# A change to a kernel

A Trainium2 kernel in Tile. Each change is traced through the code before it is run; then its result is given, and at the end why.

## The inputs

From the reference program:

~~~python
kernel_name = 'mk_decoder_postln_d2_seqx_r4_07ccd0'
~~~

The reference program's inputs, by name, type and shape:

~~~text
x: float32 [16, 128, 256]
ctx_1024: float32 [16, 128, 256]
mask_Bx1x1xS2_if1: int32 [16, 1, 1, 128]
L0_attn_c_attn_w: float32 [768, 256]
L0_attn_c_attn_b: float32 [768]
L0_attn_q2l_w: float32 [32, 16]
L0_attn_q2l_b: float32 [32]
L0_attn_kv2l_w: float32 [32, 16]
L0_attn_kv2l_b: float32 [32]
L0_attn_l2o_w: float32 [16, 32]
L0_attn_l2o_b: float32 [16]
L0_attn_wqk_w: float32 [32, 32]
L0_attn_wqk_b: float32 [32]
L0_attn_cproj_w: float32 [256, 256]
L0_attn_cproj_b: float32 [256]
L0_xattn_Wq: float32 [256, 256]
L0_xattn_bq: float32 [256]
L0_xattn_Wk: float32 [256, 256]
L0_xattn_bk: float32 [256]
L0_xattn_Wv: float32 [256, 256]
L0_xattn_bv: float32 [256]
L0_xattn_ln_gamma: float32 [256]
L0_xattn_ln_beta: float32 [256]
L0_ffn_w_gate: float32 [704, 256]
L0_ffn_w_up: float32 [704, 256]
L0_ffn_w_down: float32 [256, 704]
L1_attn_w_attn: float32 [512, 256]
L1_attn_b_attn: float32 [512]
L1_attn_w_k2: float32 [256, 256]
L1_attn_b_k2: float32 [256]
L1_attn_w_proj: float32 [256, 256]
L1_attn_b_proj: float32 [256]
L1_xattn_Wq: float32 [256, 256]
L1_xattn_bq: float32 [256]
L1_xattn_Wk: float32 [256, 256]
L1_xattn_bk: float32 [256]
L1_xattn_Wv: float32 [256, 256]
L1_xattn_bv: float32 [256]
L1_xattn_Wo: float32 [256, 256]
L1_xattn_bo: float32 [256]
L1_xattn_W1: float32 [256, 1024]
L1_xattn_b1: float32 [1024]
L1_xattn_W2: float32 [1024, 256]
L1_xattn_b2: float32 [256]
L1_xattn_g1: float32 [256]
L1_xattn_be1: float32 [256]
L1_xattn_g2: float32 [256]
L1_xattn_be2: float32 [256]
L1_ffn_weight: float32 [256, 256]
L1_ffn_bias: float32 [256]
~~~

## The kernel

This version passes the check below. Parts that the changes do not touch are left out, as marked.

~~~python
from contextlib import ExitStack
import concourse.bass as bass
import concourse.tile as tile
from concourse import mybir
from concourse._compat import with_exitstack
F32 = mybir.dt.float32
BF16 = mybir.dt.bfloat16
I32 = mybir.dt.int32
U32 = mybir.dt.uint32
AF = mybir.ActivationFunctionType
ALU = mybir.AluOpType
AX = mybir.AxisListType
B, T, D, H, HD, LAT = 16, 128, 256, 16, 16, 32
P = 128
NS = 6
W3 = 3 * 4
VW = HD + 1
FF = 704
NFC = 6
HID = 1024
EPS = 1e-5
COLS = [
# ... lines 23 to 25 left out
ROWS = [
# ... lines 27 to 29 left out
NADD = 3 * 512 + 2 * H * VW + D
BIASES = [
# ... lines 32 to 36 left out
NB = 896 + H * VW + D
def _places(parts):
    at, out = 0, {}
    for name, n in parts:
        out[name] = slice(at, at + n)
        at += n
    return out, at
COL, NCOL = _places(COLS)
ROW, NROW = _places(ROWS)
ARRAYS = [
# ... lines 47 to 58 left out
class Clock:
    def __init__(self):
        self.free = dict(PE=0.0, V=0.0, S=0.0, GP=0.0, Q=1.0)
        self.wrote, self.read = {}, {}
        self.mode = self.table = None
        self.last = 0.0
        self.kept = set()
        self.fresh = {}
    def wait(self, out, ins):
        begin = max(self.free["PE"], self.read.get(self.key(out), ("", 0.0))[1] + 0.06)
        return max((self.wrote.get(self.key(i), ("", 0.0))[1] + 0.06 for i in ins), default=0.0) - begin
    @staticmethod
    def key(ap):
        t = getattr(ap, "tensor", None)
        return getattr(t, "name", None) if t is not None else getattr(ap, "name", None)
    def run(self, eng, out, ins, cost, after=0.0):
        at = self.free[eng]
        k = self.key(out)
        for by, when in (self.wrote.get(k, (eng, 0.0)), self.read.get(k, (eng, 0.0))):
# ... lines 78 to 86 left out
        self.last = max(self.last, end + after)
    def load(self, out, size, small=False):
        self.free["Q"] += size * P / (0.28e6 if not small else 0.1e6)
        self.wrote[self.key(out)] = ("Q", self.free["Q"] + 2.0)
    def ends(self, ap):
        return float("inf") if self.key(ap) in self.kept else self.done(ap)
    def done(self, ap):
        return max(t.get(self.key(ap), ("", 0.0))[1] for t in (self.wrote, self.read))
def _cols(ap):
    n = 1
    for s in ap.shape[1:]:
        n *= s
    return n
class Timed:
    def __init__(self, clock, name, engine):
        self._c, self._n, self._e = clock, name, engine
        self.engine = engine.engine
        self.filler = None
    def fill(self, out, ins):
        bank = self._c.fresh.pop(Clock.key(out), None)
        if bank is None or self.filler is None:
            return
        lhsT, rhs = self.filler
        cost = 512 / 2400.0 * 1.04
        for _ in range(int(0.7 * self._c.wait(out, ins) / cost)):
            self._c.run("PE", bank, (), cost, 0.17)
            self._e.matmul(bank, lhsT=lhsT, rhs=rhs, start=True, stop=True)
    def _cost(self, op, out, ins, silu=False):
        n = max([_cols(out)] + [_cols(i) for i in ins])
        if self._n == "PE":
# ... lines 117 to 129 left out
        if self._n == "S":
            cost = 0.175 + n * 0.00081 + 0.09 * columns
            if op == "activation":
                table = "silu" if silu else "exp"
                if table != self._c.table:
                    cost += 1.28
                    self._c.table = table
            return cost, 0.0
        if self._n == "V":
            if op == "reciprocal":
                return 0.16 + n * 0.0062, 0.0
            if any("ps" in str(Clock.key(i)) for i in ins) or op in ("tensor_reduce", "bn_stats"):
                return 0.15 + n / 960.0, 0.0
            if op in ("tensor_scalar", "tensor_copy") and not columns:
# ... lines 144 to 150 left out
    def __getattr__(self, op):
        f = getattr(self._e, op)
        def call(*args, **kw):
            aps = [v for v in list(args) + list(kw.values()) if hasattr(v, "dtype") and hasattr(v, "shape")]
            if self._n == "PE":
                self.fill(aps[0], aps[1:])
            cost, after = self._cost(op, aps[0], aps[1:], AF.Silu in args)
            self._c.run(self._n, aps[0], aps[1:], cost, after)
            return f(*args, **kw)
        return call
@with_exitstack
def decoder_kernel(ctx: ExitStack, tc: tile.TileContext, a: dict, out: bass.AP):
    nc = tc.nc
    clock = Clock()
    V, S, PE, GP = (
        Timed(clock, n, e) for n, e in (("V", nc.vector), ("S", nc.scalar), ("PE", nc.tensor), ("GP", nc.gpsimd))
    )
    const = ctx.enter_context(tc.tile_pool(name="const", bufs=1))
    own = ctx.enter_context(tc.tile_pool(name="own", bufs=1))
    wk = ctx.enter_context(tc.tile_pool(name="wk", bufs=2))
    sm = ctx.enter_context(tc.tile_pool(name="sm", bufs=4))
    ps_s = ctx.enter_context(tc.tile_pool(name="ps_s", bufs=1, space=bass.MemoryType.PSUM))
    ps_p = ctx.enter_context(tc.tile_pool(name="ps_p", bufs=4, space=bass.MemoryType.PSUM))
    turns = {}
    def turn(name, n):
        turns[name] = turns.get(name, -1) + 1
        return turns[name] % n
    rings = {}
    size = {}
    opened = []
    def ring(pool, tag, bufs, shape, dtype, name):
        t = pool.tile(shape, dtype, tag=tag, name=name, bufs=bufs)
        held = rings.setdefault(tag, [])
        size[tag] = bufs
        opened.append(t)
        clock.kept.add(clock.key(t))
        if len(held) >= bufs:
            old = min(held, key=clock.ends)
            held.remove(old)
            clock.read[Clock.key(t)] = ("", clock.done(old))
        held.append(t)
        return t
    def mine(s, tag, shape, name, dtype=F32):
        return ring(own, f"{tag}{s}", 1, shape, dtype, name)
    w = {}
    def load(name, queue, shape=None, src=None):
        w[name] = const.tile(list(shape or a[name].shape), F32, tag=name, name=name)
        queue.dma_start(out=w[name], in_=a[name] if src is None else src)
        clock.load(w[name], 4 * _cols(w[name]))
    def load_heads(name, at=0, n=H, queue=nc.sync):
        if name not in w:
            w[name] = const.tile([P, 2, a[name].shape[2] // 2], F32, tag=name, name=name)
        src = a[name][:, :, 32 * at : 32 * (at + n)].rearrange("p k (h d) -> p k h d", d=32)
        for kc in range(2):
            queue.dma_start(
                out=w[name][:, kc, HD * at : HD * (at + n)].rearrange("p (h d) -> p h d", d=HD),
                in_=src[:, kc, :, :HD],
            )
            clock.load(w[name], 4 * HD * n, True)
    incoming = {}
    def load_input(b):
        s = b % NS
        t = mine(s, f"x{turn(f'x{s}', 2)}_", [P, 2, P], f"xT_in_{b}")
        nc.sync.dma_start(out=t, in_=a["xT"][:, :, b * T : (b + 1) * T])
        if b < 3:
            clock.load(t, 8 * P)
        else:
            arrives(t)
        incoming[b] = t
    def arrives(t):
        clock.wrote[clock.key(t)] = ("Q", max(clock.free["PE"], clock.free["Q"]) + 2.5)
    def raw(pool, tag, shape, src, queue, **kw):
        t = pool.tile(list(shape), F32, tag=tag, name=f"raw_{tag}", **kw)
        queue.dma_start(out=t, in_=src)
        clock.load(t, 4 * _cols(t))
        return t
    ctx.enter_context(tc.manual_schedule(engines={PE.engine, V.engine, S.engine, GP.engine, nc.sync.engine}))
    load("cols", nc.scalar)
    load("w_qkv", nc.sync, (P, 2, 2 * D), a["w_qkv"][:, :, : 2 * D])
    for name in ("w_q2l", "w_q2l_p"):
        load(name, nc.scalar)
    load_input(0)
    for name in ("cosT", "sinT", "w_kv2l", "w_kv2l_p", "w_wqk"):
        load(name, nc.sync)
    raw_v = raw(wk, "e", (P, 2, D), a["w_qkv"][:, :, 2 * D :], nc.scalar, bufs=4)
    brow = own.tile([P, NB - 896], F32, tag="A3", name="brow")
    GP.memset(brow, 0.0)
    for g in range(4):
        n = 512 if g < 3 else NB - 896
        nc.scalar.dma_start(
            out=brow[32 * g : 32 * g + 3, :n], in_=a["rows"][:, 512 * g : 512 * g + n].partition_broadcast(3)
        )
    clock.load(brow, 4 * 512 * 12 // P, True)
    raw_l2o = raw(own, "C3", (P, 4 * VW), a["w_l2o"], nc.sync)
    load_input(1)
    raws = {"w_gate": [], "w_up": []}
    for name, at, tag, n in (
        ("w_gate", 0, "e", 2), ("w_gate", 2, "A", 2), ("w_gate", 4, "B", 2),
        ("w_up", 0, "C", 2), ("w_up", 2, "D", 2), ("w_up", 4, "t2", 2),
    ):
        src = a[name][:, at : at + n, :]
        if tag in ("e", "t2"):
            t = raw(wk, tag, (P, n, D), src, nc.sync, bufs=4 if tag == "e" else 3)
        else:
            t = raw(own, f"{tag}{NS - 1}", (P, n, D), src, nc.sync)
        raws[name] += [(t, i, at + i) for i in range(0, n, 2)]
        if at == 0 and name == "w_gate":
            load_input(2)
    load("w_cproj", nc.sync)
    for name in ("w_x0kv", "w_x0q", "blk"):
        load(name, nc.sync)
    cols = w["cols"]
    def col(name, i=0):
        s = COL[name].start + i
        return cols[:, s : s + 1]
    def row(name):
        at = ROW[name]
        return rows[:, at.start - NADD : at.stop - NADD]
    ident = const.tile([P, P], F32, tag="ident", name="ident")
    GP.memset(ident, 0.0)
    GP.affine_select(
        out=ident, in_=ident, compare_op=ALU.not_equal, fill=1.0, base=0, pattern=[[-1, P]], channel_multiplier=1
    )
    unit = const.tile([P, 32], F32, tag="unit", name="unit")
    V.tensor_reduce(unit, ident.rearrange("p (r i) -> p i r", i=32), AX.X, ALU.add)
    later = const.tile([P, 2], F32, tag="later", name="later")
    V.tensor_scalar(later[:, 0:1], unit[:, 0:1], 1.0, None, ALU.subtract)
    V.tensor_tensor(later[:, 1:2], later[:, 0:1], unit[:, 1:2], ALU.add)
    group = const.tile([P, 4], F32, tag="group", name="group")
    V.tensor_reduce(group, ident.rearrange("p (g i) -> p g i", i=32)[:, :, :3], AX.X, ALU.add)
    sel = const.tile([P, 4, P], BF16, tag="sel", name="sel")
    V.tensor_copy(sel, group.unsqueeze(2).to_broadcast([P, 4, P]))
    b1 = COL["b1"].start
    starts = {"qkv": 0, "x0q": COL["x0q"].start, "b1": b1, "b1b": b1 + 4}
    starts.update({(n, o): COL[n].start + o for n in ("a1q", "a1k2", "x1k") for o in range(2)})
    wides = {}
    for i, name in enumerate(starts):
        if i % 2 == 0:
            pair = own.tile([P, 2, P], F32, tag=("v", "y", "yT", "x0_", "x1_")[i // 2] + str(NS - 1), name="wide")
        wides[name] = pair[:, i % 2, :]
    def widen(name):
        at = starts[name]
        columns = cols[:, at : at + 8 : 2] if isinstance(name, tuple) else cols[:, at : at + 4]
        GP.tensor_copy(
            wides[name].rearrange("p (g i) -> p g i", i=32), columns.unsqueeze(2).to_broadcast([P, 4, 32])
        )
    widen("qkv")
    ones3 = const.tile([P, P], BF16, tag="ones3", name="ones3")
    GP.memset(ones3, 1.0)
    ident_b = const.tile([P, P], BF16, tag="ident_b", name="ident_b")
    GP.tensor_copy(ident_b, ident)
    wqk_b = const.tile([P, 1], F32, tag="wqk_b", name="wqk_b")
    GP.tensor_scalar(wqk_b, col("wqk"), LAT**-0.5, None, ALU.mult)
    causal = const.tile([P, 5, 64], BF16, tag="causal", name="causal")
    for i in range(0, 5, 2):
        n = min(2, 5 - i)
        cm = wk.tile([P, 2, 64], F32, tag="bd", name="cm", bufs=1)
# ... lines 308 to 314 left out
    maxima = [const.tile([P, 4, 32], BF16, tag=f"maxima{i}", name=f"maxima{i}") for i in range(2)]
# ... lines 316 to 318 left out
    half = const.tile([P, 1], F32, tag="half", name="half")
    GP.memset(half, -0.5)
    pick = const.tile([P, 4], BF16, tag="pick", name="pick")
    pick_f = const.tile([P, 4], F32, tag="pick_f", name="pick_f")
    V.tensor_reduce(pick_f, unit[:, :W3].rearrange("p (i c) -> p c i", c=4), AX.X, ALU.add)
    V.tensor_copy(pick, pick_f)
    terms = const.tile([P, 1], F32, tag="terms", name="terms")
    V.tensor_scalar(terms, unit[:, 0:1], -998244352.0, None, ALU.mult)
    for i, term in ((1, -1753088.0), (2, -2560.0)):
        V.scalar_tensor_tensor(terms, unit[:, i : i + 1], term, terms, ALU.mult, ALU.add)
    parity, parity_half = (const.tile([P, 2], F32, tag=n, name=n) for n in ("parity", "parity_half"))
    for o in range(2):
        V.tensor_reduce(
            parity[:, o : o + 1], ident.rearrange("p (g o d) -> p o g d", o=2, d=HD)[:, o], AX.XY, ALU.add
        )
    dense = [const.tile([P, P], F32, tag=f"dense{o}", name=f"dense{o}") for o in range(2)]
# ... lines 335 to 342 left out
    strict = const.tile([P, P], F32, tag="strict", name="strict")
# ... lines 344 to 348 left out
    rows = const.tile([P, NROW - NADD], F32, tag="rows", name="rows")
    nc.gpsimd.dma_start(out=rows, in_=a["rows"][:, NADD:].partition_broadcast(P))
    clock.load(rows, 4 * (NROW - NADD))
    l2o = own.tile([P, H * VW], F32, tag="B3", name="l2o")
    nc.gpsimd.dma_start(out=l2o, in_=a["rows"][:, ROW["l2o"]].partition_broadcast(P))
    clock.load(l2o, 4 * H * VW)
    def psum(pool, tag, shape, name, dtype=F32):
        t = ring(pool, tag, 4, [P, 512], F32, "ps_" + name)
        clock.fresh[Clock.key(t)] = t[:, :]
        if dtype != F32:
            t = t.bitcast(dtype)
        n = 1
        for s in shape:
            n *= s
        v = t[:, :n]
        if len(shape) == 2:
            v = v.rearrange("p (a b) -> p a b", b=shape[1])
        elif len(shape) == 3:
            v = v.rearrange("p (a b c) -> p a b c", b=shape[1], c=shape[2])
        return v
    def bank(shape, name, dtype=F32):
        return psum(ps_p, "p", shape, name, dtype)
    def work(tag, bufs, shape, name, dtype=F32):
        return ring(wk, tag, bufs, shape, dtype, name)
    now = []
    def small(n, tag, name):
        return ring(sm, f"{tag}{now[-1].s}", 1, [P, n], F32, name)
    def three_terms(dst, src, n):
        left = src
        for i in range(2):
            t = work("silu", 1, [P, n], "term", BF16)
            S.copy(t, left)
            to = dst if i == 1 else work("fC", 1, [P, n], "left")
            V.scalar_tensor_tensor(to, t, later[:, i : i + 1], left, ALU.mult, ALU.add)
            left = to
    bts = [
        (at, const.tile([P, n], BF16, tag=f"bt{at}", name=f"bt{at}"))
        for at, n in ((0, P), (P, 3 * P), (4 * P, 3 * P), (7 * P, NB - 7 * P))
    ]
    def bt(at, n):
        first, t = [i for i in bts if i[0] <= at][-1]
        return t[:, at - first : at - first + n]
    def bias_block(p, name, spread):
        if spread:
            for o in range(2):
                PE.matmul(p, lhsT=wides[name, o], rhs=dense[o], start=(o == 0), stop=(o == 1))
        else:
            PE.matmul(p, lhsT=wides[name], rhs=ident, start=True, stop=True)
    def bias_blocks(*blocks):
        at, n = blocks[0][0], len(blocks)
        p = bank((n, P), f"bias_{at}")
        for i, (_, name, spread) in enumerate(blocks):
            bias_block(p[:, i, :], name, spread)
        t = work("t2", 3, [P, n * P], f"bias_{at}")
        S.copy(t, p)
        three_terms(bt(at, n * P), t, n * P)
    bias_blocks((0, "qkv", False))
    PE.filler = (ident_b, ones3.unsqueeze(1).to_broadcast([P, 4, P]))
    place = {name: (g, c, n) for name, g, c, n in BIASES}
    three_terms(bt(896, NB - 896), brow, NB - 896)
    g, c, n = place["a1p"]
    twice = bt(c, n)[32 * g : 32 * g + 32, :]
    GP.tensor_scalar(twice, twice, 2.0, None, ALU.mult)
    bl = const.tile([P, H * VW], BF16, tag="bl", name="bl")
    def bias_row(p, name, waits=()):
        PE.fill(p, waits)
        if name == "l2o":
            g, src = 0, bl
        else:
            g, c, n = place[name]
            src = bt(c, n)
        PE.matmul(p, lhsT=sel[:, g, :], rhs=src, start=True, stop=False)
    def moments(h, name):
        yield "V", h
        st = small(6, "bnst", f"st_{name}")
        V.bn_stats(st, h)
        mv = small(2, "bnmv", f"mv_{name}")
        V.bn_aggr(mv, st)
        yield "GP", mv
        t = small(3, "rstd", f"rstd_{name}")
        GP.tensor_scalar(t[:, 0:1], mv[:, 1:2], EPS, None, ALU.add)
        r = t[:, 1:2]
        GP.tensor_tensor(r, t[:, 0:1], half, ALU.pow)
        return mv[:, 0:1], r, t[:, 2:3]
    def layernorm(dst, h, name):
        m, r, mr = yield from moments(h, name)
        GP.tensor_scalar(mr, m, r, -1.0, ALU.mult, ALU.mult)
        yield "S", mr, h
        S.activation(dst, h, AF.Identity, bias=mr, scale=r)
    def layernorm_affine(dst, h, g, shift, name):
        m, r, _ = yield from moments(h, name)
        yield "V", m
        V.scalar_tensor_tensor(h, h, m, row(g), ALU.subtract, ALU.mult)
        yield "V", r, shift, h
        V.scalar_tensor_tensor(dst, h, r, shift, ALU.mult, ALU.add)
    xs = {}
    def new_x(b, s, name):
        k = turn(f"x{s}", 2)
        return mine(s, f"x{k}_", [P, D], f"x_{name}_{b}")
    def transposed(src, n_chunks, dst, name):
        yield "PE", "p", src
        t = bank((n_chunks, P), f"tr_{name}")
        for i in range(n_chunks):
            PE.transpose(t[:, i, :], src[:, i * P : (i + 1) * P], ident)
        yield "S", t
        S.copy(dst, t)
    def project(p, weight, rhs, bias):
        PE.fill(p, [rhs])
        g, c, n = place[bias]
        PE.matmul(p, lhsT=bt(c, P), rhs=sel[:, g : g + n // P, :], start=True, stop=False)
        for c in range(p.shape[1]):
            for kc in range(2):
                PE.matmul(
                    p[:, c, :], lhsT=weight[:, kc, c * P : (c + 1) * P], rhs=rhs[:, kc, :], start=False,
                    stop=(kc == 1 and c == p.shape[1] - 1),
                )
    def product(p, lhsT, weight, name):
        bias_row(p, name, [lhsT])
        n = lhsT.shape[1]
        for c in range(n):
            PE.matmul(p, lhsT=lhsT[:, c, :], rhs=weight[:, c, :], start=False, stop=(c == n - 1))
    def by_groups(ss, lhsT, rhs, start, stop):
        for c in range(4):
            for r in range(4):
                PE.matmul(ss[:, r, c, :], lhsT=lhsT(r, c), rhs=rhs(r, c), start=start, stop=stop and c == 3)
    def quad(name):
        t = ring(ps_s, "s", 1, [P, 4, 512], F32, "ps_" + name)
        clock.fresh[Clock.key(t)] = t[:, 0, :]
        return t.rearrange("p r (c n) -> p r c n", n=P)
    def by_parity(dst, p):
        for o in range(2):
            S.activation(dst[:, 2 * o : 2 * o + 2, :], p, AF.Identity, scale=parity[:, o : o + 1])
    def attention(b, s, q, k, v, masked, name):
        nq = q.shape[1]
        pairs = nq == 2
        rs = [slice(32 * r, 32 * r + 32) for r in range(4)]
        def begin(ss, transposed_):
            for g in range(4 if masked is None else 0):
                for r in range(4):
                    at = 96 + 32 * (r - g)
                    PE.matmul(
                        ss[rs[g], r, :, :], lhsT=ident_b[rs[r], rs[r]],
                        rhs=causal[rs[r], at : at + P].unsqueeze(1).to_broadcast([32, 4, P]), start=True, stop=False,
                    )
            for r in range(4):
                if masked is not None:
                    m = masked[32 * r : 32 * r + 3, :]
                    o = ones3[32 * r : 32 * r + 3, :]
                    PE.matmul(
                        ss[:, r], lhsT=m if transposed_ else o,
                        rhs=(o if transposed_ else m).unsqueeze(1).to_broadcast([3, 4, P]), start=True, stop=False,
                    )
        yield "PE", "quad", "mx", q, k
        ss = quad(f"s_{name}")
        begin(ss, False)
        by_groups(ss, lambda r, c: q[rs[r], c % nq, :], lambda r, c: k[rs[r], c, :], False, True)
        yield "V", ss
        nm = small(16, "nm", f"nm_{name}")
        V.tensor_reduce(nm, ss.rearrange("p r c n -> p (r c) n"), AX.X, ALU.max, negate=True)
        nm = nm.rearrange("p (r c) -> p r c", c=4)
        mx = spare.pop(0)
        left = small(16, "left", f"left_{name}").rearrange("p (r c) -> p r c", c=4)
        V.tensor_copy(mx[:, :, 0:4], nm)
        V.tensor_tensor(left, nm, mx[:, :, 0:4], ALU.subtract)
        V.tensor_copy(mx[:, :, 4:8], left)
        V.tensor_tensor(mx[:, :, 8:12], left, mx[:, :, 4:8], ALU.subtract)
        yield "PE", "p", mx
        t = bank((P,), f"tm_{name}", BF16)
        PE.transpose(t, mx.rearrange("p r c -> p (r c)"), ident_b)
        release("mx", [mx])
        spare.append(mx)
        yield "S", "mT", t
        mT = work("mT", 2, [P, P], f"mT_{name}", BF16)
        S.copy(mT, t)
        yield "PE", "quad", "e", mT
# ... lines 524 to 528 left out
        for c in range(4):
            for r in range(4):
                PE.matmul(st[:, r, c, :], lhsT=k[rs[r], c, :], rhs=q[rs[r], c % nq, :], start=masked is None, stop=False)
            for r in range(4):
                PE.matmul(
                    st[:, r, c, :], lhsT=pick[w3[r], c : c + 1].to_broadcast([W3, P]), rhs=mT[w3[r], :],
                    start=False, stop=masked is None or c == 3,
                )
        pair = [work("e", 4, [P, 2, 4, P], f"e_{name}_{i}") for i in range(2)]
        for i in range(2):
            yield "S", st, *pair
# ... lines 540 to 556 left out
        release("e", pair)
        yield "S", "t2", yp
        ys = work("t2", 3, [P, 4, P], f"ys_{name}")
        S.copy(ys, yp)
        yield "PE", "p", ys
# ... lines 562 to 574 left out
    def with_bias(b, s, name, tag):
        t = mine(s, tag, [P, D], f"xb_{name}_{b}")
        GP.tensor_tensor(t, xs[b], row(name), ALU.add)
        return t
    def features(y, s, name):
        yT = mine(s, "yT", [P, 2, P], f"yT_{name}")
        yield from transposed(y, 2, yT, name)
        return yT
    def out_proj(yT, weight, bias, residual, s, name):
        yield "PE", "p", yT
        p = bank((D,), f"op_{name}")
        product(p, yT, weight, bias)
        yield "V", p
        h = mine(s, "yT", [P, D], f"h_{name}")
        V.tensor_tensor(h, p, residual, ALU.add)
        return h
    def to_grid(dst, src, n, size, top, least, magic, low, name):
        width = n * size
        lock = "fC" if width > D else "fc"
        yield "V", lock, src
        st = work(lock, 1, [P, width], f"fc_{name}")
        s3 = src.rearrange("p (n s) -> p n s", s=size)
        am, sc, rc = (ring(sm, k + lock, 1, [P, n], F32, f"{k}_{name}") for k in ("am", "sc", "rc"))
        V.tensor_reduce(am, s3, AX.X, ALU.max, apply_absolute_value=True)
# ... lines 599 to 602 left out
        yield "V", rc, sc, st
        xn = dst
        x3 = xn.rearrange("p (n s) -> p n s", s=size)
        V.tensor_tensor(x3, s3, rc.unsqueeze(2).to_broadcast([P, n, size]), ALU.mult)
        yield "V", xn, sc, st
        V.tensor_scalar(st.bitcast(U32), xn.bitcast(U32), 0x7F800000, None, ALU.bitwise_and)
        V.tensor_scalar(st, st, 1.0, magic, ALU.max, ALU.mult)
        if low is None:
            yield "S", "silu", xn, st, sc
            ab = work("silu", 1, [P, width], f"ft_{name}")
            S.activation(ab, xn, AF.Abs)
            yield "V", ab, st, sc
            V.scalar_tensor_tensor(xn, ab, -(2.0**-23), xn, ALU.mult, ALU.add)
        yield "V", xn, st, sc
        V.tensor_tensor(xn, xn, st, ALU.add)
        V.tensor_tensor(xn, xn, st, ALU.subtract)
        yield "V", xn, sc, st
        V.tensor_tensor(
            dst.rearrange("p (n s) -> p n s", s=size), x3, sc.unsqueeze(2).to_broadcast([P, n, size]), ALU.mult
        )
    def fp4(dst, src, width, name):
        yield from to_grid(dst, src, width // 16, 16, 6.0, 1e-12, 1.5 * 2.0**22, 1.0 - 2.0**-23, name)
    def fp6(dst, src, width, name):
        yield from to_grid(dst, src, width // 32, 32, 7.5, 1e-30, 1.5 * 2.0**20, None, name)
    wv = const.tile([P, 2, H * VW], F32, tag="wv", name="wv")
    def fold_values():
        yield "PE", "p"
        t = bank((4, P), "fold_t")
        for kc in range(2):
            for oc in range(2):
                PE.transpose(t[:, 2 * kc + oc, :], raw_v[:, kc, oc * P : (oc + 1) * P], ident)
        yield "S", t
        vT = own.tile([P, 4, P], F32, tag="B4", name="fold_vT")
        S.copy(vT, t)
        yield "PE", "p"
        t = bank((P,), "fold_k")
        PE.transpose(t, w["w_kv2l"], ident)
        kT = own.tile([P, P], F32, tag="D4", name="fold_kT")
        S.copy(kT, t)
        yield "PE", "p"
        p = bank((4 * VW,), "fold_m")
        PE.matmul(p, lhsT=kT, rhs=raw_l2o, start=True, stop=True)
        m = own.tile([P, 8 * VW], F32, tag="A4", name="fold_md")
        GP.memset(m, 0.0)
        S.copy(m[:64, : 4 * VW], p[:64, :])
        S.copy(m[64:, 4 * VW :], p[64:, :])
        yield "PE", "p2", "fC", "silu"
        for kc in range(2):
            p = bank((H * VW,), f"fold_w{kc}")
            for oc in range(2):
                PE.matmul(
                    p[:, oc * 8 * VW : (oc + 1) * 8 * VW], lhsT=vT[:, 2 * kc + oc, :], rhs=m, start=True, stop=True
                )
            S.copy(wv[:, kc, :], p)
        p = bank((H * VW,), "fold_b")
        for oc in range(2):
            PE.matmul(
                p[:, oc * 8 * VW : (oc + 1) * 8 * VW], lhsT=col("qkv", 4 + oc).to_broadcast([P, P]), rhs=m,
                start=True, stop=False,
            )
            for i in range(2):
                at = (2 * oc + i) * 4 * VW
                PE.matmul(
                    p[:, at : at + 4 * VW], lhsT=col("kv2l").to_broadcast([P, P]), rhs=raw_l2o, start=False, stop=(i == 1)
                )
        V.tensor_tensor(l2o, p, l2o, ALU.add)
        three_terms(bl, l2o, H * VW)
        release("wv", [bl, wv])
    def later_biases():
        for blocks in (
            ((128, "x0q", False), (256, "a1q", True), (384, "a1k2", True)),
            ((512, "x1k", True), (640, "b1", False), (768, "b1b", False)),
        ):
            yield "PE", "p", "t2", "fC", "silu"
            bias_blocks(*blocks)
        release("bt", [t for _, t in bts])
    def values(s, name):
        v = mine(s, "v", [P, H * VW + HD], f"v_{name}")
        GP.memset(v[:, H * VW :], 0.0)
        return v
    def l0_attn(b, s):
        if b not in incoming:
            load_input(b)
        xT = incoming[b]
        xs[b] = new_x(b, s, "in")
        nc.sync.dma_start(out=xs[b], in_=a["x"][b])
        yield "PE", "p", xT
        p = bank((4, P), f"qk_{b}")
        project(p, w["w_qkv"], xT, "qkv")
        qk = mine(s, "A", [P, 4, P], f"qk_{b}")
        yield "S", p
        S.copy(qk, p)
        cos = w["cosT"].unsqueeze(1).to_broadcast([P, 4, P])
        sin = w["sinT"].unsqueeze(1).to_broadcast([P, 4, P])
        q = mine(s, "B", [P, 4, P], f"q0_{b}")
        k = mine(s, "C", [P, 4, P], f"k0_{b}")
        rot = mine(s, "D", [P, 4, P], f"rot_{b}")
        yield "PE", "quad", qk
        ps = quad(f"lat_{b}")
        PE.fill(ps, [qk])
        parts = [(x + y, x, y, 2 * j) for j, x in enumerate(("q2l", "kv2l")) for y in ("", "_p")]
        for i, (name, _, _, at) in enumerate(parts):
            for c in range(2):
                for r in range(4):
# ... lines 707 to 710 left out
                    )
        for j, dst in ((0, rot), (2, k)):
            yield "V", "t22", ps
            ro = [work("t2", 3, [P, 4, P], f"rope{i}_{j}_{b}") for i in range(2)]
            for i, tab in enumerate((cos, sin)):
                V.scalar_tensor_tensor(ro[i], ps[:, :, j + i, :], col(parts[j + i][0]), tab, ALU.add, ALU.mult)
            yield "GP", *ro, *([ps] if j == 0 else [])
            GP.tensor_tensor(dst, ro[0], ro[1], ALU.add)
        yield "PE", "p", rot
        p = bank((4, P), f"qfk_{b}")
        PE.matmul(p, lhsT=w["w_wqk"], rhs=rot, start=True, stop=True)
        yield "S", p
        S.activation(q, p, AF.Identity, bias=wqk_b, scale=LAT**-0.5)
        yield "PE", "p", "wv", xT
        p = bank((H * VW,), f"v0_{b}")
        product(p, xT, wv, "l2o")
        yield "S", p
        v = values(s, f"a0_{b}")
        S.copy(v[:, : H * VW], p)
        y = yield from attention(b, s, q, k, v, None, f"a0_{b}")
        yield "PE", "bt", y
        yT = yield from features(y, s, f"a0_{b}")
        h = yield from out_proj(yT, w["w_cproj"], "cproj", xs[b], s, f"a0_{b}")
        xs[b] = new_x(b, s, "a0")
        yield from layernorm(xs[b], h, f"a0_{b}")
    def context(b, s, name):
        t = mine(s, "ctx", [P, 2, P], f"ctx_{name}_{b}")
        nc.sync.dma_start(out=t, in_=a["ctxT"][:, :, b * T : (b + 1) * T])
        arrives(t)
        return t
    def l0_xattn(b, s, ctx_):
# ... lines 742 to 747 left out
        xT = yield from features(xs[b], s, f"x0_{b}")
        yield "PE", "p2", kv, xT
        p2 = bank((2, P), f"x0m_{b}")
        for c in range(2):
            PE.matmul(
                p2[:, c, :], lhsT=kv[:, c * P : (c + 1) * P], rhs=kv[:, D + c * P : D + (c + 1) * P],
                start=True, stop=True,
            )
        p = bank((2, P), f"x0q_{b}")
        project(p, w["w_x0q"], xT, "x0q")
        yield "S", p, p2
        qT = mine(s, "B", [P, 2, P], f"x0q_{b}")
        S.copy(qT, p)
        yield "V", "bd", p2
        bd = work("bd", 1, [P, 2, P], f"bd_{b}")
        V.tensor_tensor(bd, p2, w["blk"].unsqueeze(1).to_broadcast([P, 2, P]), ALU.mult)
        yield "PE", "p", bd, qT
        p3 = bank((2, P), f"x0a_{b}")
        for c in range(2):
            PE.matmul(p3[:, c, :], lhsT=qT[:, c, :], rhs=bd[:, c, :], start=True, stop=True)
        yield "V", p3
        h = mine(s, "yT", [P, D], f"h_x0_{b}")
        V.tensor_tensor(h, p3.rearrange("p a b -> p (a b)"), xs[b], ALU.add)
        xb = with_bias(b, s, "x0b", "y")
        z = mine(s, "C", [P, D], f"z_x0_{b}")
        yield from layernorm_affine(z, h, "x0g", xb, f"x0i_{b}")
        xs[b] = new_x(b, s, "x0")
        yield from layernorm(xs[b], z, f"x0_{b}")
    gu = const.tile([P, 2, 2, FF], F32, tag="gu", name="gu")
    down = const.tile([P, NFC, D], F32, tag="down", name="qw_down")
    wf = const.tile([P, 2, D], F32, tag="qw_f1", name="qw_f1")
    def quantised_weights():
        yield ("V",)
        downs = []
        for which, name in enumerate(("w_gate", "w_up")):
            for t, i, j in raws[name]:
                q = t[:, i : i + 2, :].rearrange("p j d -> p (j d)")
                yield from fp4(q, q, 2 * D, f"{name}_{j}")
                yield "PE", "p"
                p = bank((4, P), f"wt_{name}_{j}")
                for jj in range(2):
                    for kc in range(2):
                        PE.transpose(p[:, 2 * kc + jj, :], q[:, jj * D + kc * P : jj * D + (kc + 1) * P], ident)
                n = min(2 * P, FF - j * P)
                yield "S", p
                for kc in range(2):
                    S.copy(
                        gu[:, which, kc, j * P : j * P + n],
                        p[:, 2 * kc : 2 * kc + 2, :].rearrange("p j n -> p (j n)")[:, :n],
                    )
            for at, n in ((0, 384), (384, 320)):
                q = mine(NS - 1, "ABCD"[len(downs)], [P, n], f"raw_down_{which}_{at}")
                nc.sync.dma_start(out=q, in_=a["w_down"][:, which, at : at + n])
                downs.append((which, at // P, n, q))
        for j, f0, n, q in downs:
            yield from fp4(q, q, n, f"down_{j}_{f0}")
            yield "PE", "p"
            t = bank((3, P), f"wt_down_{j}_{f0}")
            for f in range(3):
                m = min(P, n - f * P)
                PE.transpose(t[:m, f, :], q[:, f * P : f * P + m], ident)
            yield "S", t
            if f0 == 0:
                S.copy(down[:, 0:3, j * P : (j + 1) * P], t)
            else:
                S.copy(down[:, 3:5, j * P : (j + 1) * P], t[:, 0:2, :])
                S.copy(down[:64, 5, j * P : (j + 1) * P], t[:64, 2, :])
        release("gu", [gu, down])
        release("place", [gu])
        for j in range(2):
            yield "V", "t2"
            q = work("t2", 3, [P, D], f"raw_f1_{j}")
            nc.sync.dma_start(out=q, in_=a["w_f1"][:, j, :])
            arrives(q)
# ... lines 822 to 824 left out
    def l0_ffn(b, s):
# ... lines 826 to 831 left out
        for j in range(2):
            cs = slice(j * w2, (j + 1) * w2)
            yield "PE", "p2", qT
            pg, pu = (bank((w2,), f"{n}_{b}_{j}") for n in ("pg", "pu"))
            for which, p in enumerate((pg, pu)):
                for kc in range(2):
                    PE.matmul(p, lhsT=qT[:, kc, :], rhs=gu[:, which, kc, cs], start=(kc == 0), stop=(kc == 1))
            yield "S", "silu", pg, pu
            si = work("silu", 1, [P, w2], f"silu_{b}_{j}")
            S.activation(si, pg, AF.Silu)
            yield "V", si, pu
# ... lines 843 to 860 left out
        r = mine(s, "yT", [P, D], f"h_f0_{b}")
        V.tensor_tensor(r, p, xs[b], ALU.add)
        xs[b] = new_x(b, s, "f0")
        yield from layernorm(xs[b], r, f"f0_{b}")
    def l1_attn(b, s):
# ... lines 866 to 885 left out
        for o in range(2):
            GP.tensor_scalar(
                ka[:, 2 * o : 2 * o + 2, :], ka[:, 2:4, :], parity_half[:, o : o + 1], parity_half[:, o : o + 1],
                ALU.mult, ALU.add,
            )
        v = values(s, f"a1_{b}")
# ... lines 892 to 907 left out
        for c in range(4):
            for r in range(4):
                PE.matmul(ss[:, r, c, :], lhsT=ka[rs[r], c, :], rhs=qa[rs[r], c % 2, :], start=True, stop=True)
        pair = [work("e", 4, [P, 2, 4, P], f"maT_{b}_{i}") for i in range(2)]
        yield "V", ss, *pair
        V.tensor_tensor(
# ... lines 914 to 927 left out
        for i in range(2):
            PE.matmul(p[:, i, :], lhsT=y[:, i * P : (i + 1) * P], rhs=ident, start=(i == 0), stop=False)
        for i in range(2):
            for o in range(2):
# ... lines 932 to 944 left out
    def l1_xattn(b, s, ctx_):
        yield "V", "mi"
        mi = work("mi", 2, [P, P], f"mi_{b}", I32)
        nc.sync.dma_start(out=mi, in_=a["mask"][:, b * T : (b + 1) * T].partition_broadcast(P))
        q = mine(s, "B", [P, 2, P], f"x1q_{b}")
        k = mine(s, "C", [P, 4, P], f"x1k_{b}")
        arrives(mi)
        yield "V", "mb", mi
        mb = work("mb", 2, [P, P], f"mb_{b}")
        V.tensor_scalar(mb, mi, 0.0, None, ALU.not_equal)
        mr = mine(s, "mr", [P, P], f"mr_{b}", BF16)
# ... lines 956 to 974 left out
        S.activation(q, p, AF.Identity, scale=HD**-0.5)
# ... lines 976 to 982 left out
        for i in range(2):
# ... lines 984 to 986 left out
            yield "S", p
            ff.append(mine(s, "AD"[i], [P, 4, P], f"ff{i}_{b}"))
            S.activation(ff[i], p, AF.Relu)
        xb = with_bias(b, s, "be2", "B")
# ... lines 991 to 993 left out
        for c in range(8):
            PE.matmul(p, lhsT=ff[c // 4][:, c % 4, :], rhs=w["w_2"][:, c, :], start=False, stop=(c == 7))
        yield "V", p
        h = mine(s, "yT", [P, D], f"h_ff_{b}")
        V.tensor_tensor(h, p, t, ALU.add)
        z = mine(s, "y", [P, D], f"z_x1_{b}")
        yield from layernorm_affine(z, h, "g2", xb, f"x1j_{b}")
        xs[b] = new_x(b, s, "x1")
        yield from layernorm(xs[b], z, f"x1_{b}")
    def l1_ffn(b, s):
        yield "V", xs[b]
        if b + NS < B:
            load_input(b + NS)
        q = mine(s, "y", [P, D], f"f1q_{b}")
        yield from fp6(q, xs[b], D, f"f1_{b}")
        qT = yield from features(q, s, f"f1_{b}")
        h = yield from out_proj(qT, wf, "f1", xs[b], s, f"f1_{b}")
        y = mine(s, "y", [P, D], f"out_{b}")
        yield from layernorm(y, h, f"f1_{b}")
        nc.sync.dma_start(out=out[b], in_=y)
    def stages(b, s):
        ctx_ = context(b, s, "")
        yield from l0_attn(b, s)
        yield from l0_xattn(b, s, ctx_)
        yield from l0_ffn(b, s)
        yield from l1_attn(b, s)
        yield from l1_xattn(b, s, ctx_)
        yield from l1_ffn(b, s)
        release(f"place{s}", [xs[b]])
    places = {"quad": ("s", 1), "p": ("p", 1), "p2": ("p", 2), "t2": ("t2", 1), "t22": ("t2", 2)}
    places.update((tag, (tag, 1)) for tag in ("fc", "fC", "silu", "bd", "mT", "mi", "mb"))
    free = {"e": [0.0, 0.0], "mx": [0.0, 0.0], "gu": [], "wv": [], "bt": []}
    for s in range(NS):
        free[f"place{s}"] = [0.0] if s < NS - 1 else []
    def release(name, tiles):
        if name == "place":
            name = f"place{NS - 1}"
        at = max(clock.done(t) for t in tiles)
        free[name].extend([at] * (B if name in ("gu", "wv", "bt") else 1))
    class Run:
        def __init__(self, age, s, gen, need):
            self.age, self.s, self.gen, self.need, self.ready, self.held = age, s, gen, need, 0.0, []
        def start(self):
            at = clock.free[self.need[0]]
            tiles = [clock.wrote.get(clock.key(n), ("", 0.0))[1] + 0.06 for n in self.need[1:] if not isinstance(n, str)]
            at = max([at] + (tiles or [self.ready]))
            for n in self.need[1:]:
                if not isinstance(n, str):
                    continue
                if n in places:
                    tag, k = places[n]
                    held = sorted(clock.ends(t) for t in rings.get(tag, []))
                    if len(held) == size.get(tag):
                        at = max(at, held[k - 1])
                elif not free[n]:
# ... lines 1049 to 1053 left out
            return at
        def step(self):
            for n in self.need[1:]:
                if isinstance(n, str) and n in free:
                    free[n].remove(min(free[n]))
            clock.last = 0.0
            now[:] = [self]
            self.need = next(self.gen, None)
            self.ready = clock.last
            named = [clock.key(n) for n in (self.need or ())[1:] if not isinstance(n, str)]
            was = self.held + opened
            self.held = [t for t in was if clock.key(t) in named]
            clock.kept.difference_update({clock.key(t) for t in was} - set(named))
            opened.clear()
    for name, at in (("w_a1qk", 0), ("w_a1qk", H), ("w_a1k2", 0)):
        load_heads(name, at)
    load("w_a1p", nc.sync)
    for name in ("w_x1q", "w_x1k"):
        load_heads(name)
    for name in ("w_x1v", "w_x1o", "w_1", "w_2"):
        load(name, nc.sync)
    runs = [
        Run(-1, NS, fold_values(), ("PE",)), Run(0.7, NS, later_biases(), ("PE",)),
        Run(0.5, NS, quantised_weights(), ("V",)),
    ]
    opened.clear()
    clock.kept.clear()
    for b in range(B):
        runs.append(Run(b, b % NS, stages(b, b % NS), ("PE", f"place{b % NS}")))
    while runs:
        able = [(r.start(), r.age, r) for r in runs]
        able = [r for r in able if r[0] is not None]
        first = min(r[0] for r in able)
        run = min((r for r in able if r[0] <= first), key=lambda r: (not r[2].held, round(r[2].ready / 3), r[1]))[2]
        run.step()
        if run.need is None:
            runs.remove(run)
def _arrays(i):
    import numpy as np
    f = np.float32
    def split(m):
        return np.ascontiguousarray(m.reshape(-1, P, m.shape[1]).transpose(1, 0, 2))
    def heads32(m):
        o = np.zeros((H, 32) + m.shape[1:], f)
        o[:, :HD] = m.reshape((H, HD) + m.shape[1:])
        return o.reshape((512,) + m.shape[1:])
    def diag(m, n, times=1):
        r, c = m.shape
        o = np.zeros((n * r, n * c), f)
        for k in range(n):
            o[k * r : (k + 1) * r, k * c : (k + 1) * c] = m
        return np.concatenate([o] * times, 0)
    def ones17(m, one):
        o = np.full(m.shape[:-1] + (H, VW), one, f)
        o[..., :HD] = m.reshape(m.shape[:-1] + (H, HD))
        return o.reshape(m.shape[:-1] + (H * VW,))
# ... lines 1110 to 1117 left out
    cosT = np.tile(np.cos(ang).T, (4, 1)).astype(f)
    sinT = np.tile((np.sin(ang) * sign).T, (4, 1)).astype(f)
# ... lines 1120 to 1124 left out
    cols = {
        "qkv": L0["c_attn_b"].reshape(6, P).T,
        "q2l": np.tile(L0["q2l_b"], 4)[:, None], "q2l_p": np.tile(L0["q2l_b"][swap], 4)[:, None],
        "kv2l": np.tile(L0["kv2l_b"], 4)[:, None], "kv2l_p": np.tile(L0["kv2l_b"][swap], 4)[:, None],
        "wqk": np.tile(L0["wqk_b"], 4)[:, None],
# ... lines 1130 to 1134 left out
    rows = {
        "l2o": ones17(np.tile(L0["l2o_b"], H), 1.0), "cproj": L0["cproj_b"],
# ... lines 1137 to 1140 left out
    def pad(m):
        o = np.zeros((NFC * P, m.shape[1]), f)
        o[:FF] = m
        return split(o)
    l2o = np.zeros((LAT, VW), f)
    l2o[:, :HD] = L0["l2o_w"].T
    wa = A1["w_attn"]
    out = {
# ... lines 1149 to 1155 left out
        "w_kv2l": diag(L0["kv2l_w"].T, 4, 2), "w_kv2l_p": diag(L0["kv2l_w"][swap].T, 4, 2),
        "w_wqk": diag(L0["wqk_w"].T, 4), "w_l2o": diag(l2o, 4), "w_cproj": split(L0["cproj_w"].T),
        "w_x0q": split(X0["Wq"].T), "w_x0kv": split(np.concatenate([X0["Wk"], X0["Wv"]], 0).T),
        "w_gate": pad(i["L0_ffn_w_gate"]), "w_up": pad(i["L0_ffn_w_up"]), "w_down": split(i["L0_ffn_w_down"]),
# ... lines 1160 to 1167 left out
def kernel(**inputs):
# ... lines 1169 to 1173 left out
    host = _arrays({k: _np.asarray(v) for k, v in inputs.items()})
    nc = _bacc.Bacc("TRN2", target_bir_lowering=False, num_devices=1)
    arrays, args = {}, {}
    for name, shape in ARRAYS:
# ... lines 1178 to 1180 left out
        args[name] = nc.dram_tensor(f"in_{name}_dram", v.shape, _mybir.dt.from_np(v.dtype), kind="ExternalInput").ap()
    res = nc.dram_tensor("out_0_dram", (B, T, D), F32, kind="ExternalOutput").ap()
# ... lines 1183 to 1187 left out
~~~

## The check

Each version is built for the chip and then run in the instruction-level simulator with its race detector on. The run must end, and the outputs must be finite and agree with the reference within bounds. A version can fail by a data race, a semaphore race, a deadlock, NaN or inf, wrong values, a read of memory that it has not written, or a refusal by the build. The simulator fills memory that was never written with NaN and refuses most reads of bytes that still belong to an earlier tile. Tile gives a tile its slot at its first write; tiles of one tag take their slots in the order in which the code first writes them, while other ready work may be reordered; a deadlock over slots is found when the kernel is built.

## Change 1, to the kernel above

~~~diff
--- before.py
+++ after.py
@@ -376,9 +376,11 @@
     def three_terms(dst, src, n):
         left = src
         for i in range(2):
+            yield ("S", "silu", left) if i == 1 else ("S", "silu", "fC", left)
             t = work("silu", 1, [P, n], "term", BF16)
+            to = dst if i == 1 else work("fC", 1, [P, n], "left")
             S.copy(t, left)
-            to = dst if i == 1 else work("fC", 1, [P, n], "left")
+            yield "V", t, left, to
             V.scalar_tensor_tensor(to, t, later[:, i : i + 1], left, ALU.mult, ALU.add)
             left = to
     bts = [
@@ -396,16 +398,20 @@
             PE.matmul(p, lhsT=wides[name], rhs=ident, start=True, stop=True)
     def bias_blocks(*blocks):
         at, n = blocks[0][0], len(blocks)
+        yield "PE", "p"
         p = bank((n, P), f"bias_{at}")
         for i, (_, name, spread) in enumerate(blocks):
             bias_block(p[:, i, :], name, spread)
+        yield "S", "t2", p
         t = work("t2", 3, [P, n * P], f"bias_{at}")
         S.copy(t, p)
-        three_terms(bt(at, n * P), t, n * P)
-    bias_blocks((0, "qkv", False))
+        yield from three_terms(bt(at, n * P), t, n * P)
+    for _ in bias_blocks((0, "qkv", False)):
+        pass
     PE.filler = (ident_b, ones3.unsqueeze(1).to_broadcast([P, 4, P]))
     place = {name: (g, c, n) for name, g, c, n in BIASES}
-    three_terms(bt(896, NB - 896), brow, NB - 896)
+    for _ in three_terms(bt(896, NB - 896), brow, NB - 896):
+        pass
     g, c, n = place["a1p"]
     twice = bt(c, n)[32 * g : 32 * g + 32, :]
     GP.tensor_scalar(twice, twice, 2.0, None, ALU.mult)
@@ -637,23 +643,27 @@
         yield "PE", "p"
         t = bank((P,), "fold_k")
         PE.transpose(t, w["w_kv2l"], ident)
+        yield "S", t
         kT = own.tile([P, P], F32, tag="D4", name="fold_kT")
         S.copy(kT, t)
         yield "PE", "p"
         p = bank((4 * VW,), "fold_m")
         PE.matmul(p, lhsT=kT, rhs=raw_l2o, start=True, stop=True)
+        yield "S", p
         m = own.tile([P, 8 * VW], F32, tag="A4", name="fold_md")
         GP.memset(m, 0.0)
         S.copy(m[:64, : 4 * VW], p[:64, :])
         S.copy(m[64:, 4 * VW :], p[64:, :])
-        yield "PE", "p2", "fC", "silu"
         for kc in range(2):
+            yield "PE", "p"
             p = bank((H * VW,), f"fold_w{kc}")
             for oc in range(2):
                 PE.matmul(
                     p[:, oc * 8 * VW : (oc + 1) * 8 * VW], lhsT=vT[:, 2 * kc + oc, :], rhs=m, start=True, stop=True
                 )
+            yield "S", p
             S.copy(wv[:, kc, :], p)
+        yield "PE", "p"
         p = bank((H * VW,), "fold_b")
         for oc in range(2):
             PE.matmul(
@@ -665,16 +675,16 @@
                 PE.matmul(
                     p[:, at : at + 4 * VW], lhsT=col("kv2l").to_broadcast([P, P]), rhs=raw_l2o, start=False, stop=(i == 1)
                 )
+        yield "V", p
         V.tensor_tensor(l2o, p, l2o, ALU.add)
-        three_terms(bl, l2o, H * VW)
+        yield from three_terms(bl, l2o, H * VW)
         release("wv", [bl, wv])
     def later_biases():
         for blocks in (
             ((128, "x0q", False), (256, "a1q", True), (384, "a1k2", True)),
             ((512, "x1k", True), (640, "b1", False), (768, "b1b", False)),
         ):
-            yield "PE", "p", "t2", "fC", "silu"
-            bias_blocks(*blocks)
+            yield from bias_blocks(*blocks)
         release("bt", [t for _, t in bts])
     def values(s, name):
         v = mine(s, "v", [P, H * VW + HD], f"v_{name}")
~~~

### Trace

1. The hunks in order.
   - `three_terms` becomes a generator. It takes `silu` (1 slot) and `fC` (1 slot) after a yield, opens `to` before `S.copy`, and yields to V before the `scalar_tensor_tensor`.
   - `bias_blocks` becomes a generator. It takes a `p` bank, then a `t2` tile (3 slots), then runs the two terms.
   - The two setup calls are drained by `for _ in ...: pass`.
   - `fold_values` gets yields before S and V work on PSUM. The combined `"p2", "fC", "silu"` claim goes. `m` (A4), `vT` (B4) and `kT` (D4) now live across more yields.
   - `later_biases` drops `yield "PE", "p", "t2", "fC", "silu"` and delegates to the generators.

2. Setup drains. Is every part still executed? `for _ in bias_blocks(...)` exhausts the inner `yield from`, so `bt0` and the `brow` terms are fully emitted before the doubling of `twice`. `opened.clear()` and `clock.kept.clear()` later remove the kept marks. `now` is not used by `work`. Closed.

3. Values. Pass i=0: t = bf16(src), left = -t + src, since `later[:,0]` is unit minus 1. Pass i=1: the same with `later[:,1]`, written to dst. Opening `to` before `S.copy` changes no operand. `fC` in pass 0 is a fresh tile; pass 1 reads it as `left` and writes `dst`. Values hold, and each write precedes its read in code order, so Tile can order them.

4. Do repeated names `term` and `left` confuse `kept`? At `yield "V", t, left, to` both keys are named, so `ends` gives inf and no other run sees `silu` or `fC` as free. At `yield ("S","silu",left)` the term key is dropped and left stays. The V step that ends `three_terms` reaches the next yield and drops both. Each tag has one slot, so two runs never hold the same name. Closed.

5. Is there a lock inversion on `silu` against `fC`? Pass 0 claims both together; pass 1 holds `fC` and wants `silu`. `to_grid` with width 512 holds `fC`, and fp4 passes a non-None `low`, so it asks for no `silu`. fp6 has width 256, hence `fc`, and asks for `silu` without wanting `fC`. The `l0_ffn` users come after `yield "PE", "bt", y`, and `free["bt"]` is empty until `later_biases` ends. No circular claim is seen among these.

6. PSUM. `fold_w0` opens a bank under `"p"`, is named at `yield "S", p`, is copied, then `fold_w1` does the same. The fold_b group is 2 oc matmuls with start=True and 4 with start=False, over disjoint column halves. By the Trainium skill's PSUM page, the second start clears bits for the whole bank, but oc=0's group is complete by then, since its two follow-ups precede it. The order is unchanged. Closed.

7. Does m in A4 meet run 4's `mine(4, "A")`? `m` was allocated outside `ring`, so the ring does not count it. Run 4 could write A4 only after m's readers. If `S.copy(qk, p)` were emitted before fold_b, S would stall on A4 and a later PE read of qk could stall PE. However, fold has age -1, and inputs for b ≥ 3 are given arrival `max(PE, Q) + 2.5` after the whole weight queue, so fold is very likely emitted first. Possible, but weak.

8. `t2` slots. Which tiles take them? `raw(wk, "t2", ..., bufs=3)` holds `w_up` chunks 4 and 5 in one of three slots and bypasses `ring`. Its last read is in `quantised_weights`, in the sixth and last fp4 of the raws, by V and the steps following. Until then two physical slots remain, while `size["t2"]` says 3.
   - Before: `later_biases` opened bias_128, copied it and ran both terms in one step. No other run could emit between, so raw + bias was at most 2 slots at the next rope.
   - After: `yield "S", "t2", p` opens bias_128, then `yield ("S", "silu", "fC", left)` and `yield "V", t, left, to` hand control away while its V read is not yet emitted.

9. A rope step in that window: `yield "V", "t22", ps` maps to `("t2", 2)`. Ring holds, for instance, bias_0 (done) and bias_128 (inf): length 2 of size 3, so there is no delay at all. With three held, sorted [done, done, inf], `held[1]` is finite. The claim is granted. It opens `ro[0]` and `ro[1]`. Physical demand: raw w_up, bias_128, ro0, ro1 = 4 tiles for 3 slots.

10. What frees a slot for `ro[1]`? Its first write is a V `scalar_tensor_tensor`. ro0 is freed by `GP.tensor_tensor(dst, ro[0], ro[1])`, which needs ro1. bias_128 is freed after the V `scalar_tensor_tensor` of pass 0, emitted later on V. raw is freed after fp4 work, also later on V. `manual_schedule` names V, so its emitted order is taken as fixed, and the queue is strict FIFO by the Trainium skill's TensorE page. V waits on itself: a cycle.

11. Does the existing `ys` holder show that this pattern is harmless? `ys` is held across `yield "PE", "p", ys` and its reader is PE, so V may wait while PE frees it. The bias tile is different because its reader is V. The difference is real.

12. How likely is the window hit? At startup V is crowded: `three_terms` on `brow`, six fp4 passes holding `fC`, and fold's `V.tensor_tensor(l2o, p, l2o, ...)`, which waits for a late load. `yield "V", p` does not name l2o, so it may be picked early and push `free["V"]` far forward. `later_biases` can sit at V with bias_128 or bias_512, or wait for `fC` while an fp4 holds it. Runs 0 to 2 reach rope in the same span, each twice. The tie key is `(not held, round(ready/3), age)`: both hold tiles, and age 0 beats 0.7 for the same rounding. Parts of `start`, `run` and `_cost` are left out, so the exact emission cannot be fixed by hand. If both bias blocks go through V before the first rope, nothing happens.

13. Reads of uninitialised memory or races: the `bt` slices that `later_biases` writes are still gated by `release("bt")`, and `bl` and `wv` by `release("wv")`, both after the last emitted writer. Tile adds the semaphores. No new operand type appears. Space is unchanged, since no tile grows.

14. Weighing: values, names, PSUM and the `silu`/`fC` claims close. The open fault is `t2`: a bias tile awaiting a V read, beside an uncounted raw tile, lets a rope pair be placed ahead of that read on V. It depends on the computed order, but the busy startup makes it more likely than not. It would surface as a slot deadlock when the kernel is built, ahead of any numeric fault. If the order happens to avoid it, the version should pass.

Verdict before the run: it deadlocks (chance of passing: 45 in 100).

### Result

The version deadlocked.

~~~text
DeadlockException: Deadlock detected!
Tile ps_lat_1_463 (needed by I-464, InstMatmult from kernel.py::159) is waiting for a slot of tag 's' of pool 'ps_s' (bufs=1); all of that tag's slots are held by ps_lat_0_362.
Tile rope1_2_0_452 (needed by I-454, InstTensorScalarPtr from kernel.py::159) is waiting for a slot of tag 't2' of pool 'wk' (bufs=3); all of that tag's slots are held by bias_512_448, raw_t2_119, rope0_2_0_451.
Tile raw_down_0_0_626 (needed by I-627, InstDMACopy from kernel.py::810) is waiting for a slot of tag 'A5' of pool 'own' (bufs=1); all of that tag's slots are held by raw_A5_111.
If the tiles on a line above must be live at the same time, raise bufs= for their tag or give some of them another tag.
  line 1193, in kernel: with _tile.TileContext(nc) as tc:
~~~

## Trying a fix

Steps 8 to 10 found this cycle: bias_512_448, raw_t2_119 and rope0_2_0_451 fill the three t2 slots, and rope1_2_0_452 waits. The ps_lat_1_463 and raw_down_0_0_626 lines likely follow from it. The ring must count the raw tile until its last read is emitted.

~~~diff
--- before.py
+++ after.py
@@ -252,4 +252,6 @@
         if tag in ("e", "t2"):
             t = raw(wk, tag, (P, n, D), src, nc.sync, bufs=4 if tag == "e" else 3)
+            if tag == "t2":
+                rings.setdefault(tag, []).append(t)
         else:
             t = raw(own, f"{tag}{NS - 1}", (P, n, D), src, nc.sync)
@@ -799,4 +801,5 @@
                     for kc in range(2):
                         PE.transpose(p[:, 2 * kc + jj, :], q[:, jj * D + kc * P : jj * D + (kc + 1) * P], ident)
+                clock.kept.discard(clock.key(t))
                 n = min(2 * P, FF - j * P)
                 yield "S", p
@@ -1089,4 +1092,5 @@
     opened.clear()
     clock.kept.clear()
+    clock.kept.add(clock.key(raws["w_up"][-1][0]))
     for b in range(B):
         runs.append(Run(b, b % NS, stages(b, b % NS), ("PE", f"place{b % NS}")))
~~~

With the raw tile and a bias tile both kept, held[1] is infinite, so a rope pair waits until the bias reads are emitted. No tile or value changes. The emitted order does change. The longer lives of l2o in B3 and fold_md in A4, which the ring does not count, could give a second deadlock if run 3 or 4 came early; their late inputs make that less likely. Chance of passing: 72 in 100.

The patched version passed the check.

The pass confirms that counting and keeping the raw `t2` tile lets the build order the instructions; the patched version was not run on a chip. The patch cures the fault for the check. While the raw tile lives, it gives up a rope pair placed beside a bias tile or any other `t2` tile that a run still holds. The two raw tiles of tag `e` stay uncounted beside `free["e"]`; the check passes with them so. The three hunks were tested only together.

## Why change 1 failed

A claim's count of usable slots is right only if it includes every tile that still occupies the tag's slots. `raw` calls `pool.tile` directly, so `rings["t2"]` never listed the raw tile, and `start()` counted one usable slot too many. Before the change `bias_blocks` ran in one step, so the bias tile's V reads were emitted before another run could open a rope pair. The order of V fixed by `manual_schedule` turns the excess claim into a cycle.

On a chip. The build stops while the instructions are being ordered, so no program exists and nothing reaches a chip.

The trace in hindsight. Steps 8 to 10 decided it, and they hold on the cycle. Step 8 errs on the raw tile's last reader: "Its last read is in `quantised_weights`, in the sixth and last fp4 of the raws, by V and the steps following"; fp4 writes in place and the last readers are the `PE.transpose` calls. Step 10's "raw is freed after fp4 work, also later on V" is loose in the same way, though those calls wait for that V work. Step 1 counts `kT` (D4) among the tiles that now live across more yields; that is false, since one yield lies between its write and its only read both before and after the change. Step 3's "left = -t + src" is false on the first partition of each group of 32, where `later[:, 0:1]` is 0 and `left` stays `src`; the operands are unchanged by the edit, so its conclusion stands. Step 12 rested on left-out parts of `start`, `run` and `_cost`; the result settles that the window is hit, with `bias_512`, one of the two tiles step 12 names, where steps 8 and 9 used `bias_128`. Step 7's A4 doubt does not appear in the message, whose A5 line concerns another tile, and the patched version passed with A4 still uncounted.

To carry over. When an atomic emission step is split by yields in a hand-ordered kernel, list every tile of each shared tag that is live at the new yields, including those allocated outside the counting helper, and compare with `bufs`. Where they exceed it, ask whether the last reads or writes that free a slot are ordered behind the write that waits for it; only then is there a deadlock.
